# A change to a kernel

A Trainium2 kernel in Tile for eight cores. Each change is traced through the code before it is run; then its result is given, and at the end why.

## The inputs

From the reference program:

~~~python
kernel_name = 'mk_seq_preln_d1_jaxref_r2_0fa339'
~~~

The reference program's inputs, by name, type and shape, before any split over the cores:

~~~text
L0_attn_x: bfloat16 [2, 4096, 512]
L0_attn_ln_gamma: bfloat16 [512]
L0_attn_ln_beta: bfloat16 [512]
L0_attn_W_in: bfloat16 [2048, 512]
L0_attn_conv_w: bfloat16 [1024, 1, 4]
L0_attn_conv_b: bfloat16 [1024]
L0_attn_A_log: bfloat16 [1024, 16]
L0_attn_D_param: bfloat16 [1024]
L0_attn_W_xproj: bfloat16 [33, 1024]
L0_attn_W_dt: bfloat16 [1024, 33]
L0_attn_b_dt: bfloat16 [1024]
L0_attn_W_out: bfloat16 [512, 1024]
L0_ffn_cond: bfloat16 [4, 2048, 256]
L0_ffn_mask: bfloat16 [4, 2048]
L0_ffn_W_shared: bfloat16 [512, 512]
L0_ffn_W_expert: bfloat16 [512, 512]
L0_ffn_W_gate: bfloat16 [512, 7]
L0_ffn_bias: bfloat16 [512]
~~~

## The kernel

This version passes the check below. Lines that stand in the diff are not repeated here, as marked.

~~~python
from concourse import mybir
import concourse.bass as bass
DT = mybir.dt
ALU = mybir.AluOpType
ACTF = mybir.ActivationFunctionType
AX = mybir.AxisListType
BF = DT.bfloat16
FP = DT.float32
T = 512
NCH = 8
NS = 16
EPS = 1e-5
CH4 = ("core_b", "hbm")
def input_shard_spec():
    return {
        "L0_attn_conv_w": (CH4, None, None),
        "L0_attn_conv_b": (CH4,),
        "L0_attn_A_log": (CH4, None),
        "L0_attn_D_param": (CH4,),
        "L0_attn_W_dt": (CH4, None),
        "L0_attn_b_dt": (CH4,),
        "L0_attn_W_xproj": (None, CH4),
        "L0_attn_W_out": (None, CH4),
    }
def kernel(tc, ins, outs):
    nc = tc.nc
    V, S, G, PE = nc.vector, nc.scalar, nc.gpsimd, nc.tensor
    x_in = ins["L0_attn_x"]
    out = outs[0]
    pid = nc.partition_id()
    b = pid // 4
    q = pid % 4
    xgd = [nc.dram_tensor(f"xgd{c}", [8, 128, 512], BF) for c in range(NCH)]
    cd = [nc.dram_tensor(f"cd{c}", [NS, T], BF) for c in range(NCH)]
    og = [nc.dram_tensor(f"og{c}", [8, 128, 512], BF) for c in range(NCH)]
    import contextlib
    with contextlib.ExitStack() as es:
        cp = es.enter_context(tc.tile_pool(name="const", bufs=1))
        pers = es.enter_context(tc.tile_pool(name="pers", bufs=1))
        wk = es.enter_context(tc.tile_pool(name="wk", bufs=2))
        sm = es.enter_context(tc.tile_pool(name="sm", bufs=4))
        ap_ = es.enter_context(tc.tile_pool(name="ap", bufs=10))
        gp = es.enter_context(tc.tile_pool(name="gp", bufs=3))
# ... lines 44 to 53 stand in the diff
        G.affine_select(out=idf[:], in_=idf[:], pattern=[[-1, 128]], compare_op=ALU.is_equal,
                        fill=0.0, base=0, channel_multiplier=1)
        V.tensor_copy(out=ident[:], in_=idf[:])
        dmat = cp.tile([128, 65], BF, name="dmat")
        V.memset(dmat[:], 0.0)
        for h in range(2):
            hs = slice(h * 64, h * 64 + 64)
            V.tensor_copy(out=dmat[hs, 1:65], in_=idf[hs, hs])
            V.tensor_sub(out=dmat[hs, 0:64], in0=dmat[hs, 0:64], in1=ident[hs, hs])
        drep = cp.tile([128, 65, NS], BF, name="drep")
        V.tensor_copy(out=drep[:], in_=dmat[:].unsqueeze(2).to_broadcast([128, 65, NS]))
        hm = cp.tile([128, 2], FP, name="hm")
# ... lines 66 to 71 stand in the diff
            t = cp.tile(shape, dt, name=name)
            (eng or nc.sync).dma_start(out=t[:], in_=src)
            return t
        def x_own_tile(t, tok):
            nc.sync.dma_start(out=t, in_=x_in[bass.ds(b, 1), tok, :].rearrange("o p f -> (o p) f"))
        def ln_tiles(xts, res, slow):
            n = len(xts)
            mv = sm.tile([128, 4, 2], FP, name="mv")
# ... lines 80 to 89 stand in the diff
                yield
            for i, xt in enumerate(xts):
                xn = wk.tile([128, 512], BF, name="xn")
                V.tensor_scalar(out=xn[:], in0=xt[:], scalar1=mv[:, i, 0:1], scalar2=rs[:, i:i + 1],
                                op0=ALU.subtract, op1=ALU.mult)
# ... lines 95 to 102 stand in the diff
            for j in range(4):
                x_own_tile(t[j][:], slice(c * T + j * 128, c * T + (j + 1) * 128))
            return t
        x0 = x_chunk(0)
        win = wk.tile([128, 4, 512], BF, name="win", tag="wnat", bufs=1)
        W_in = ins["L0_attn_W_in"]
        nc.scalar.dma_start(out=win[:, 0:2, :], in_=W_in[bass.ds(q * 256, 256), :].rearrange("(m p) k -> p m k", p=128))
        nc.scalar.dma_start(out=win[:, 2:4, :], in_=W_in[bass.ds(q * 256 + 1024, 256), :].rearrange("(m p) k -> p m k", p=128))
        gam = load([128, 4], ins["L0_attn_ln_gamma"][:].rearrange("(k p) -> p k", p=128), "gam")
        bet = load([128, 4], ins["L0_attn_ln_beta"][:].rearrange("(k p) -> p k", p=128), "bet")
        cw = load([128, 2, 4], ins["L0_attn_conv_w"][:].rearrange("(m p) o k -> p m (o k)", p=128), "cw")
        cb = load([128, 2], ins["L0_attn_conv_b"][:].rearrange("(m p) -> p m", p=128), "cb")
        al = load([128, 2, NS], ins["L0_attn_A_log"][:].rearrange("(m p) n -> p m n", p=128), "al")
# ... lines 116 to 122 stand in the diff
        def f32(src, shape, name):
            t = cp.tile(shape, FP, name=name)
            V.tensor_copy(out=t[:], in_=src)
            return t
        gamf = f32(gam[:], [128, 4], "gamf")
        cbf = f32(cb[:], [128, 2], "cbf")
        cwf = f32(cw[:], [128, 2, 4], "cwf")
        dpf = f32(dp[:], [128, 2], "dpf")
        bdtf = f32(bdt[:], [128, 2], "bdtf")
        A = cp.tile([128, 2, NS], FP, name="A")
        S.activation(A[:], al[:], ACTF.Exp)
        V.tensor_scalar(out=A[:], in0=A[:], scalar1=-1.0, scalar2=None, op0=ALU.mult)
        Ab = cp.tile([128, 2, NS], FP, name="Ab")
        V.tensor_scalar(out=Ab[:], in0=A[:], scalar1=0.001, scalar2=None, op0=ALU.mult)
        iA = cp.tile([128, 2, NS], FP, name="iA")
        V.tensor_scalar(out=iA[:], in0=A[:], scalar1=1e-8, scalar2=None, op0=ALU.add)
        V.reciprocal(out=iA[:], in_=iA[:])
        iAb = cp.tile([128, 2, NS], BF, name="iAb")
        V.tensor_copy(out=iAb[:], in_=iA[:])
        iAr = cp.tile([128, 2, NS], FP, name="iAr")
        V.tensor_copy(out=iAr[:], in_=iAb[:])
        wt = cp.tile([128, 4, 4, 128], BF, name="wt")
        biasx = cp.tile([128, 4], FP, name="biasx")
        bps = psm.tile([128, 4], FP, name="bps", tag="mm")
        for k in range(4):
            tp = psm.tile([128, 4, 128], BF, name="tp", tag="mm")
            for m in range(4):
                PE.transpose(out=tp[:, m, :], in_=win[:, m, k * 128:(k + 1) * 128], identity=ident[:])
            wraw = wk.tile([128, 4, 128], BF, name="wraw", bufs=1)
            S.copy(wraw[:], tp[:])
            V.tensor_scalar(out=wt[:, k, :, :], in0=wraw[:], scalar1=gamf[:, k:k + 1], scalar2=None, op0=ALU.mult)
            for m in range(4):
                PE.matmul(bps[:, m:m + 1], lhsT=wraw[:, m, :], rhs=bet[:, k:k + 1], start=(k == 0 and m == 0),
                          stop=(k == 3 and m == 3), skip_group_check=True)
        V.tensor_copy(out=biasx[:], in_=bps[:])
        cdg = cp.tile([128, 2, 4, 128], BF, name="cdg")
        idg = cp.tile([128, 2, NS, 128], BF, name="idg")
        for m in range(2):
            for k in range(4):
                V.tensor_scalar(out=cdg[:, m, k, :], in0=ident[:], scalar1=cwf[:, m, k:k + 1], scalar2=None, op0=ALU.mult)
        wxT = cp.tile([128, 2, 33], BF, name="wxT")
        tp = psm.tile([128, 2, 34], BF, name="tpx", tag="mm")
# ... lines 165 to 197 stand in the diff
            PE.transpose(out=tp[:], in_=iAb[:, m, :], identity=ident[:])
            V.tensor_copy(out=iAT[:, m, :], in_=tp[:])
        woT = cp.tile([128, 2, 512], BF, name="woT")
        wsT = cp.tile([128, 4, 512], BF, name="wsT")
        weT = cp.tile([128, 4, 512], BF, name="weT")
        carry = [cp.tile([128, NS], BF, name=f"carry{m}") for m in range(2)]
        def late_weights():
            for m in range(2):
                for n in range(NS):
                    V.tensor_scalar(out=idg[:, m, n, :], in0=ident[:], scalar1=iAr[:, m, n:n + 1], scalar2=None, op0=ALU.mult)
        def ffn_weights():
            for m in range(2):
                tp = psm.tile([128, 4, 128], BF, name="tp", tag="mm")
                for j in range(4):
                    PE.transpose(out=tp[:, j, :], in_=wout[:, j, m * 128:(m + 1) * 128], identity=ident[:])
                S.copy(woT[:, m, :], tp[:].rearrange("p a b -> p (a b)"))
                yield
            for nm, dst in (("L0_ffn_W_shared", wsT), ("L0_ffn_W_expert", weT)):
                src = wk.tile([128, 4, 512], BF, name="wffn", tag="wnat", bufs=1)
                nc.sync.dma_start(out=src[:], in_=ins[nm][:].rearrange("(j p) k -> p j k", p=128))
                for k in range(4):
                    tp = psm.tile([128, 4, 128], BF, name="tp", tag="mm")
                    for j in range(4):
                        PE.transpose(out=tp[:, j, :], in_=src[:, j, k * 128:(k + 1) * 128], identity=ident[:])
                    S.copy(dst[:, k, :], tp[:].rearrange("p a b -> p (a b)"))
# ... lines 223 to 239 stand in the diff
                              in_=xgd[c][bass.ds(b * 4, 4)].rearrange("j p f -> p j f"))
            d["xnT"] = xnT
# ... lines 242 to 247 stand in the diff
            if c == 0:
                V.memset(xpre[:, :, 0:3], 0.0)
            else:
                S.copy(xpre[:, :, 0:3], st[c - 1]["xpre"][:, :, T:T + 3])
            for m in range(2):
# ... lines 253 to 348 stand in the diff
            xs = d["xs"]
            tp = psm.tile([128, 4, 2, 128], BF, name="tp_xT", tag="mm")
# ... lines 351 to 357 stand in the diff
            d["xT"] = xT
# ... lines 359 to 372 stand in the diff
            bT = wk.tile([128, 4, NS], BF, name="bT")
            V.tensor_copy(out=bT[:], in_=psb[:])
            d["crow"] = crow
            yield
            bl = wk.tile([128, NS], BF, name="bl", bufs=3)
            V.tensor_tensor(out=bl[:], in0=drep[:, 64, :], in1=bT[:, 3, :], op=ALU.mult)
            d["bl"] = bl
            bd = wk.tile([128, 4, 65, NS], BF, name="bd")
            d["bd"] = bd
            for i in range(4):
                V.tensor_tensor(out=bd[:, i], in0=drep[:], in1=bT[:, i, :].unsqueeze(1).to_broadcast([128, 65, NS]), op=ALU.mult)
                if i % 2:
# ... lines 385 to 393 stand in the diff
            V.tensor_tensor(out=cbp[:], in0=psb2[:], in1=crow[:], op=ALU.mult)
            xg = wk.tile([128, 2, T], BF, name="xg", bufs=3)
            d["xg"] = xg
            yield
# ... lines 398 to 404 stand in the diff
            t = wk.tile([128, 4, T], BF, name="cbc", bufs=3)
            nc.sync.dma_start(out=t[:].rearrange("p n t -> p (n t)"),
                              in_=cd[c][ng * 4:ng * 4 + 4, :].rearrange("n t -> (n t)").partition_broadcast(128))
            st[c].setdefault("cbc", {})[ng] = t
        SL = [(c, ng, m, k) for c in range(NCH) for ng in range(4) for m in range(2) for k in range(4)]
        NSL = len(SL)
        LA, LW, LAG = 9, 2, 11
        at, wps, gts, cgs = {}, {}, {}, {}
        def emit_a(s):
            c, ng, m, k = SL[s]
            n = ng * 4 + k
            a = ap_.tile([128, T], FP, name="a")
            S.activation(a[:], st[c]["dt"][:, m, :], ACTF.Exp, scale=A[:, m, n:n + 1])
            at[s] = a
        def emit_w(s):
            c, ng, m, k = SL[s]
            n = ng * 4 + k
            d = st[c]
            wp = psw.tile([128, T], FP, name="wp")
            for i in range(8):
                w = 65 if i < 7 else 64
                PE.matmul(wp[:, i * 64:i * 64 + w], lhsT=d["xT"][:, i % 2, i // 2, m, :], rhs=d["bd"][:, i // 2, 0:w, n],
                          start=(i == 0), stop=(i == 7 and c == 0), skip_group_check=True)
            if c > 0:
                p = st[c - 1]
                PE.matmul(wp[:, 0:1], lhsT=p["xT"][:, 1, 3, m, :], rhs=p["bl"][:, n:n + 1],
                          start=False, stop=False, skip_group_check=True)
                PE.matmul(wp[:, 0:1], lhsT=ident[:], rhs=carry[m][:, n:n + 1], start=False, stop=True, skip_group_check=True)
            wps[s] = wp
        def emit_scan(s):
            c, ng, m, k = SL[s]
            n = ng * 4 + k
            g = s // 4
            if k == 0:
                gts[g] = gp.tile([128, 4, T], BF, name="gt")
            gt = gts[g]
            V.tensor_tensor_scan(out=gt[:, k, :], data0=wps.pop(s)[:], data1=at.pop(s)[:],
                                 initial=0.0, op0=ALU.add, op1=ALU.mult)
            if k == 3:
                if c < NCH - 1:
                    G.tensor_copy(out=carry[m][:, ng * 4:ng * 4 + 4], in_=gt[:, :, T - 1])
                cg = gp.tile([128, 4, T], BF, name="cg", bufs=3)
                G.tensor_tensor(out=cg[:], in0=gt[:], in1=st[c]["cbc"][ng][:], op=ALU.mult)
                cgs[g] = cg
                del gts[g]
        def emit_y(s):
            c, ng, m, k = SL[s]
            n = ng * 4 + k
            d = st[c]
            if n == 0:
                d[("yp", m)] = psy.tile([128, T], FP, name=f"yp{m}", bufs=1)
                if m == 0:
                    d["yz"] = wk.tile([128, 2, T], BF, name="yz")
            yp = d[("yp", m)]
            PE.matmul(yp[:], lhsT=idg[:, m, n, :], rhs=cgs[s // 4][:, k, :], start=(n == 0), stop=False)
            if n == NS - 1:
                PE.matmul(yp[:], lhsT=ident[:], rhs=d["xg"][:, m, :], start=False, stop=True)
# ... lines 462 to 487 stand in the diff
            for h in range(2):
                for r in range(4):
# ... lines 490 to 514 stand in the diff
            for k in range(4):
                PE.transpose(out=tp[:, k, :], in_=xf[:, k * 128:(k + 1) * 128], identity=ident[:])
            yield
            xfT = wk.tile([128, 4, 128], BF, name="xfT", bufs=1)
            S.copy(xfT[:], tp[:])
            yield
            pg = psm.tile([128, 7], FP, name="ps_gate", tag="mm")
            for k in range(4):
                PE.matmul(pg[:], lhsT=xfT[:, k, :], rhs=wg[:, k, :], start=(k == 0), stop=(k == 3))
            yield
# ... lines 525 to 539 stand in the diff
            S.copy(sh[:], p1[:])
# ... lines 541 to 562 stand in the diff
                                  in_=og[c][:, h * 64:(h + 1) * 64, :])
            yield
        def run(g):
            for _ in g:
                pass
        es.enter_context(tc.manual_schedule(engines={mybir.EngineType.PE, mybir.EngineType.Activation,
                                                     mybir.EngineType.DVE, mybir.EngineType.Pool}))
        def ln_chunk(c, xts):
            xnT = wk.tile([128, 4, 4, 128], BF, name="xnT", bufs=2)
            run(ln_tiles(xts, [xnT[:, j].rearrange("p a b -> p (a b)") for j in range(4)], 0))
            st[c]["xnT"] = xnT
# ... lines 574 to 579 stand in the diff
        ln_chunk(1, x1)
# ... lines 581 to 586 stand in the diff
        def chain(*gs):
# ... lines 588 to 597 stand in the diff
            p1 = c + 1 < NCH
# ... lines 599 to 641 stand in the diff
                        load_cbc(nxt // 4, nxt % 4)
                if s >= LAG:
                    emit_y(s - LAG)
            if not done:
                print("bg left over", c)
                run(bg)
        for s in range(NSL - LAG, NSL):
            emit_y(s)
        for g in bstream:
            run(g)
        run(be1(NCH - 1))
        run(be2(NCH - 1))
~~~

## The check

Each version is built for the chip and then run in the instruction-level simulator with its race detector on. The run must end, and the outputs must be finite and agree with the reference within bounds. A version can fail by a data race, a semaphore race, a deadlock, NaN or inf, wrong values, a read of memory that it has not written, or a refusal by the build. The simulator fills memory that was never written with NaN and refuses most reads of bytes that still belong to an earlier tile. Tile gives a tile its slot at its first write; tiles of one tag take their slots in the order in which the code first writes them, while other ready work may be reordered; a deadlock over slots is found when the kernel is built. The race detector takes semaphore waits and drains, with what follows from them, as order. Queue order serves between TensorE's matmuls and transposes, except in the row-tile case below; on another engine it does not order a compute instruction's write after an earlier compute instruction's read, whatever the distance. It also counts as data races, when nothing orders them, two engines on one PSUM bank and 32-partition quadrant, reads included; two matmuls from different row tiles of one tiling mode into one bank and quadrant; and two Pool instructions in which different Q7 cores both read or both write the same 16 partitions, the cores being counted from each operand's start partition. A wait on an engine's compute instruction covers its earlier compute instructions. Most reads of SBUF or PSUM bytes last written under another tensor's name are refused, padding included.

## Change 1, to the kernel above

~~~diff
--- before.py
+++ after.py
@@ -44,10 +44,11 @@
         psw = es.enter_context(tc.psum_pool(name="psw", bufs=3))
         psy = es.enter_context(tc.psum_pool(name="psy", bufs=2))
         psm = es.enter_context(tc.psum_pool(name="psm", bufs=3))
-        rvd = [nc.dram_tensor(f"rvd{c}", [128, 8, 256], BF) for c in range(NCH)]
-        recv = rvd
-        g0 = [pers.tile([128, T], BF, name="g0B"), pers.tile([128, T], BF, name="g0C"), pers.tile([8, T], BF, name="g0D")]
-        xpd = [nc.dram_tensor(f"xpd{c}", [8, 33, T], BF) for c in range(NCH)]
+        rvd = [nc.dram_tensor(f"rvd{c}", [128, 8, 256], BF) for c in range(NCH - 1)]
+        rlast = pers.tile([128, 8, 256], BF, name="rlast")
+        recv = rvd + [rlast]
+        xpd = [nc.dram_tensor(f"xpd{c}", [8, 32, T], BF) for c in range(NCH)]
+        xpe = [nc.dram_tensor(f"xpe{c}", [8, 1, T], BF) for c in range(NCH)]
         idf = cp.tile([128, 128], FP, name="idf")
         ident = cp.tile([128, 128], BF, name="ident")
         G.memset(idf[:], 1.0)
@@ -66,6 +67,8 @@
         V.tensor_reduce(out=hm[:], in_=idf[:].rearrange("p (h r) -> p h r", h=2), axis=AX.X, op=ALU.add)
         mhalf = cp.tile([128, 4], FP, name="mhalf")
         V.memset(mhalf[:], -0.5)
+        mone = cp.tile([128, 1], FP, name="mone")
+        V.memset(mone[:], -1.0)
         ones1 = cp.tile([1, 128], BF, name="ones1")
         V.memset(ones1[:], 1.0)
         def load(shape, src, name, eng=None, dt=BF):
@@ -80,10 +83,16 @@
             for i, xt in enumerate(xts):
                 st = sm.tile([128, 6], FP, name="bst")
                 V.bn_stats(out=st[:], in_=xt[:])
+                if slow:
+                    yield
                 V.bn_aggr(out=mv[:, i, :], in_=st[:])
+            if slow:
+                yield
             vv = sm.tile([128, 4], FP, name="vv")
             V.tensor_scalar(out=vv[:, 0:n], in0=mv[:, 0:n, 1], scalar1=1.0 + EPS, scalar2=EPS * EPS,
                             op0=ALU.mult, op1=ALU.add)
+            if slow:
+                yield
             rs = sm.tile([128, 4], FP, name="rs")
             G.tensor_tensor(out=rs[:, 0:n], in0=vv[:, 0:n], in1=mhalf[:, 0:n], op=ALU.pow)
             for _ in range(slow):
@@ -95,8 +104,6 @@
                 tp = psm.tile([128, 4, 128], BF, name="tp", tag="mm")
                 for k in range(4):
                     PE.transpose(out=tp[:, k, :], in_=xn[:, k * 128:(k + 1) * 128], identity=ident[:])
-                if slow:
-                    yield
                 S.copy(res[i], tp[:].rearrange("p a b -> p (a b)"))
         def x_chunk(c):
             t = [wk.tile([128, 512], BF, name="x0", tag="xt", bufs=4) for j in range(4)]
@@ -116,7 +123,9 @@
         dp = load([128, 2], ins["L0_attn_D_param"][:].rearrange("(m p) -> p m", p=128), "dp")
         wdt = load([128, 2, 33], ins["L0_attn_W_dt"][:].rearrange("(m p) k -> p m k", p=128), "wdt")
         bdt = load([128, 2], ins["L0_attn_b_dt"][:].rearrange("(m p) -> p m", p=128), "bdt")
-        wxp = load([33, 256], ins["L0_attn_W_xproj"][:], "wxp")
+        wxp = cp.tile([33, 256], BF, name="wxp")
+        nc.sync.dma_start(out=wxp[0:32, :], in_=ins["L0_attn_W_xproj"][1:33, :])
+        nc.sync.dma_start(out=wxp[32:33, :], in_=ins["L0_attn_W_xproj"][0:1, :])
         wout = load([128, 4, 256], ins["L0_attn_W_out"][:].rearrange("(j p) d -> p j d", p=128), "wout")
         wg = load([128, 4, 7], ins["L0_ffn_W_gate"][:].rearrange("(k p) e -> p k e", p=128), "wg")
         fb = load([1, 512], ins["L0_ffn_bias"][:].rearrange("(o f) -> o f", o=1), "fb")
@@ -165,33 +174,23 @@
         for m in range(2):
             PE.transpose(out=tp[:, m, 0:33], in_=wxp[:, m * 128:(m + 1) * 128], identity=ident[0:33, 0:33])
         V.tensor_copy(out=wxT[:], in_=tp[:, :, 0:33])
-        selF = cp.tile([128, NS], FP, name="selF")
-        V.tensor_reduce(out=selF[:], in_=idf[:].rearrange("p (r n) -> p n r", n=NS), axis=AX.X, op=ALU.add)
-        bp2 = cp.tile([128, 2], FP, name="bp2")
-        V.tensor_reduce(out=bp2[:], in_=idf[:].rearrange("p (h r) -> p h r", h=2), axis=AX.X, op=ALU.add)
-        b82 = cp.tile([8, 2], FP, name="b82")
-        V.tensor_reduce(out=b82[:], in_=idf[0:8, 0:8].rearrange("p (h r) -> p h r", h=2), axis=AX.X, op=ALU.add)
-        pm = cp.tile([128, 1], FP, name="pm")
-        V.tensor_copy(out=pm[:], in_=bp2[:, bass.ds(b, 1)])
-        pm8 = cp.tile([8, 1], FP, name="pm8")
-        V.tensor_copy(out=pm8[:], in_=b82[:, bass.ds(b, 1)])
-        sel = cp.tile([128, NS], BF, name="sel")
-        V.tensor_scalar(out=sel[:], in0=selF[:], scalar1=pm[:, 0:1], scalar2=None, op0=ALU.mult)
-        wdB = cp.tile([128, 2, 128], BF, name="wdB")
-        wdC = cp.tile([128, 2, 128], BF, name="wdC")
-        wd0 = cp.tile([8, 2, 128], BF, name="wd0")
+        sel = cp.tile([128, 32], BF, name="sel")
+        selF = cp.tile([128, 32], FP, name="selF")
+        V.tensor_reduce(out=selF[:], in_=idf[:].rearrange("p (r n) -> p n r", n=32), axis=AX.X, op=ALU.add)
+        V.tensor_copy(out=sel[:], in_=selF[:])
+        wdBC = cp.tile([128, 2, 128], BF, name="wdBC")
+        wd0 = cp.tile([4, 2, 128], BF, name="wd0")
         for m in range(2):
-            for o, dst in ((1, wdB), (17, wdC)):
-                rep = wk.tile([128, 8, NS], BF, name="rep", bufs=1)
-                V.tensor_copy(out=rep[:], in_=wdt[:, m, o:o + NS].unsqueeze(1).to_broadcast([128, 8, NS]))
-                tp = psm.tile([128, 128], BF, name="tpw", tag="mm")
-                PE.transpose(out=tp[:], in_=rep[:].rearrange("p r n -> p (r n)"), identity=ident[:])
-                V.tensor_scalar(out=dst[:, m, :], in0=tp[:], scalar1=pm[:, 0:1], scalar2=None, op0=ALU.mult)
-            rep0 = wk.tile([128, 8], BF, name="rep0")
-            V.tensor_copy(out=rep0[:], in_=wdt[:, m, 0:1].to_broadcast([128, 8]))
-            tp = psm.tile([8, 128], BF, name="tpw0", tag="mm")
+            rep = wk.tile([128, 4, 32], BF, name="rep", bufs=1)
+            V.tensor_copy(out=rep[:], in_=wdt[:, m, 1:33].unsqueeze(1).to_broadcast([128, 4, 32]))
+            tp = psm.tile([128, 128], BF, name="tpw", tag="mm")
+            PE.transpose(out=tp[:], in_=rep[:].rearrange("p r n -> p (r n)"), identity=ident[:])
+            V.tensor_copy(out=wdBC[:, m, :], in_=tp[:])
+            rep0 = wk.tile([128, 4], BF, name="rep0")
+            V.tensor_copy(out=rep0[:], in_=wdt[:, m, 0:1].to_broadcast([128, 4]))
+            tp = psm.tile([4, 128], BF, name="tpw0", tag="mm")
             PE.transpose(out=tp[:], in_=rep0[:], identity=ident[:])
-            V.tensor_scalar(out=wd0[:, m, :], in0=tp[:], scalar1=pm8[:, 0:1], scalar2=None, op0=ALU.mult)
+            V.tensor_copy(out=wd0[:, m, :], in_=tp[:])
         iAT = cp.tile([NS, 2, 128], BF, name="iAT")
         for m in range(2):
             tp = psm.tile([NS, 128], BF, name="tpi", tag="mm")
@@ -223,17 +222,22 @@
                     yield
         cc = es.enter_context(tc.collective(
             replica_groups=[list(range(8))],
-            shared_outs=[t[:] for t in recv + g0 + xgd[1:] + xpd[1:] + og], sems=4 * NCH))
+            shared_outs=[t[:] for t in recv + xgd[2:] + xpd + xpe + og], sems=4 * NCH))
         sems = cc.sems
         st = [dict() for _ in range(NCH)]
+        hold = [False]
         def fe0(c):
             d = st[c]
             xt = wk.tile([128, 512], BF, name="xt", tag="xt", bufs=4)
             nc.sync.dma_start(out=xt[:], in_=x_in[bass.ds(b, 1), bass.ds(q * 128 + c * T, 128), :].rearrange("o p f -> (o p) f"))
+            yield
+            yield
             yield
             snd = wk.tile([128, 512], BF, name="xsnd", bufs=1)
             yield from ln_tiles([xt], [snd[:]], 6)
             n = cc.remote_dma_broadcast_einops(xgd[c][:], snd[:], remote_sem=sems[4 * c], repeat="R p f -> S R p f")
+            for _ in range(4):
+                yield
             cc.wait_inc(sems[4 * c], n, acquire=[xgd[c][:]])
             xnT = wk.tile([128, 4, 4, 128], BF, name="xnT", bufs=2)
             nc.sync.dma_start(out=xnT[:].rearrange("p j k t -> p j (k t)"),
@@ -242,6 +246,8 @@
             yield
         def in_proj_x(c):
             d = st[c]
+            while "xnT" not in d:
+                yield
             xnT = d["xnT"]
             xpre = wk.tile([128, 2, T + 3], BF, name="xpre", bufs=2)
             d["xpre"] = xpre
@@ -253,96 +259,74 @@
                 ps = psm.tile([128, T], FP, name="ps_in", tag="mm")
                 for k in range(4):
                     PE.matmul(ps[:], lhsT=wt[:, k, m, :], rhs=xnT[:, :, k, :], start=(k == 0), stop=(k == 3))
-                yield
+                    if k % 2:
+                        yield 0.53
                 S.activation(xpre[:, m, 3:T + 3], ps[:], ACTF.Identity, bias=biasx[:, m:m + 1])
-            yield
         def act_group(c1, c2):
-            jobs = []
-            fins = []
+            hold[0] = True
             if c1 is not None:
-                d1 = st[c1]
-                dtt = wk.tile([128, 2, T], FP, name="dtt")
-                d1["dt"] = dtt
-                gB, gC, gD = d1["g"]
-                def mk_dt(m):
-                    def pe():
-                        ps = psm.tile([128, T], FP, name="ps_dt", tag="mm")
-                        PE.matmul(ps[:], lhsT=wdB[:, m, :], rhs=gB[:], start=True, stop=False)
-                        PE.matmul(ps[:], lhsT=wdC[:, m, :], rhs=gC[:], start=False, stop=False)
-                        PE.matmul(ps[:], lhsT=wd0[:, m, :], rhs=gD[:], start=False, stop=True)
-                        return ps
-                    def act(ps):
-                        S.activation(dtt[:, m, :], ps[:], ACTF.Softplus, bias=bdtf[:, m:m + 1])
-                    return pe, act
-                def fin():
-                    V.tensor_scalar(out=dtt[:], in0=dtt[:], scalar1=0.001, scalar2=None, op0=ALU.add)
-                fins.append(fin)
-                jobs += [mk_dt(0), mk_dt(1)]
+                dtt = st[c1]["dt"]
+                S.activation(dtt[:], dtt[:], ACTF.Softplus)
             if c2 is not None:
-                d2 = st[c2]
-                xs = wk.tile([128, 2, T], BF, name="xs", bufs=3)
-                zs = wk.tile([128, 2, T], BF, name="zs", bufs=4)
-                d2["xs"], d2["zs"] = xs, zs
-                def mk_cv(m):
-                    def pe():
-                        ps = psm.tile([128, T], FP, name="ps_cv", tag="mm")
-                        for k in range(4):
-                            PE.matmul(ps[:], lhsT=cdg[:, m, k, :], rhs=d2["xpre"][:, m, k:k + T], start=(k == 0), stop=(k == 3))
-                        return ps
-                    def act(ps):
-                        S.activation(xs[:, m, :], ps[:], ACTF.Silu, bias=cbf[:, m:m + 1])
-                    return pe, act
-                def mk_z(m):
-                    def pe():
-                        ps = psm.tile([128, T], FP, name="ps_z", tag="mm")
-                        for k in range(4):
-                            PE.matmul(ps[:], lhsT=wt[:, k, 2 + m, :], rhs=d2["xnT"][:, :, k, :], start=(k == 0), stop=(k == 3))
-                        return ps
-                    def act(ps):
-                        S.activation(zs[:, m, :], ps[:], ACTF.Silu, bias=biasx[:, 2 + m:3 + m])
-                    return pe, act
-                jobs += [mk_cv(0), mk_cv(1), mk_z(0), mk_z(1)]
-            fl = []
-            na = 0
-            for i, (pe, act) in enumerate(jobs):
-                fl.append(pe())
-                if len(fl) - na == 2:
-                    jobs[na][1](fl[na])
-                    na += 1
-                yield "hold" if na else None
-            while na < len(jobs):
-                jobs[na][1](fl[na])
-                na += 1
-            yield
-            for f in fins:
-                f()
+                xs, zs = st[c2]["xs"], st[c2]["zs"]
+                S.activation(xs[:], xs[:], ACTF.Silu)
+                S.activation(zs[:], zs[:], ACTF.Silu)
+            hold[0] = False
+            if c1 is not None:
+                yield
+                yield
+                V.tensor_scalar(out=dtt[:], in0=dtt[:], scalar1=0.001, scalar2=None, op0=ALU.add)
+        def pre_dt(c):
+            d = st[c]
+            dtt = wk.tile([128, 2, T], FP, name="dtt")
+            d["dt"] = dtt
+            g, gD = d["g"]
+            for m in range(2):
+                ps = psm.tile([128, T], FP, name="ps_dt", tag="mm")
+                PE.matmul(ps[:], lhsT=wdBC[:, m, :], rhs=g[:], start=True, stop=False)
+                PE.matmul(ps[:], lhsT=wd0[:, m, :], rhs=gD[:], start=False, stop=True)
+                yield 0.53
+                S.activation(dtt[:, m, :], ps[:], ACTF.Identity, bias=bdtf[:, m:m + 1])
+        def pre_xz(c):
+            d = st[c]
+            xs = wk.tile([128, 2, T], BF, name="xs", bufs=3)
+            zs = wk.tile([128, 2, T], BF, name="zs", bufs=4)
+            d["xs"], d["zs"] = xs, zs
+            for m in range(2):
+                ps = psm.tile([128, T], FP, name="ps_cv", tag="mm")
+                for k in range(4):
+                    PE.matmul(ps[:], lhsT=cdg[:, m, k, :], rhs=d["xpre"][:, m, k:k + T], start=(k == 0), stop=(k == 3))
+                    if k % 2:
+                        yield 0.53
+                S.activation(xs[:, m, :], ps[:], ACTF.Identity, bias=cbf[:, m:m + 1])
+            for m in range(2):
+                ps = psm.tile([128, T], FP, name="ps_z", tag="mm")
+                for k in range(4):
+                    PE.matmul(ps[:], lhsT=wt[:, k, 2 + m, :], rhs=d["xnT"][:, :, k, :], start=(k == 0), stop=(k == 3))
+                    if k % 2:
+                        yield 0.53
+                S.activation(zs[:, m, :], ps[:], ACTF.Identity, bias=biasx[:, 2 + m:3 + m])
         def xproj(c):
             d = st[c]
             xs = d["xs"]
             ps = psm.tile([33, T], FP, name="ps_xp", tag="mm")
             for m in range(2):
                 PE.matmul(ps[:], lhsT=wxT[:, m, :], rhs=xs[:, m, :], start=(m == 0), stop=(m == 1))
-            yield
+            yield 0.53
             xpb = wk.tile([33, T], BF, name="xpb", bufs=1)
             S.copy(xpb[:], ps[:])
             sem = sems[4 * c + 1]
-            if c == 0:
-                d["g"] = g0
-                n = 0
-                for t, lo, hi in ((g0[0], 1, 17), (g0[1], 17, 33), (g0[2], 0, 1)):
-                    n += cc.remote_dma_broadcast_einops(t[:], xpb[lo:hi, :], remote_sem=sem, repeat="R p f -> S (R p) f")
-                cc.wait_inc(sem, n, acquire=[t[:] for t in g0])
-            else:
-                n = cc.remote_dma_broadcast_einops(xpd[c][:], xpb[:], remote_sem=sem, repeat="R p f -> S R p f")
-                cc.wait_inc(sem, n, acquire=[xpd[c][:]])
-                gb = wk.tile([128, T], BF, name="gb")
-                gc = wk.tile([128, T], BF, name="gc")
-                gd = wk.tile([8, T], BF, name="gd")
-                d["g"] = [gb, gc, gd]
-                for r in range(8):
-                    nc.sync.dma_start(out=gb[r * 16:r * 16 + 16, :], in_=xpd[c][r, 1:17, :])
-                    nc.sync.dma_start(out=gc[r * 16:r * 16 + 16, :], in_=xpd[c][r, 17:33, :])
-                nc.sync.dma_start(out=gd[:], in_=xpd[c][:, 0, :])
+            n = cc.remote_dma_broadcast_einops(xpd[c][:], xpb[0:32, :], remote_sem=sem, repeat="R p f -> S R p f")
+            n += cc.remote_dma_broadcast_einops(xpe[c][:], xpb[32:33, :], remote_sem=sem, repeat="R p f -> S R p f")
+            if c > 0:
+                for _ in range(4):
+                    yield
+            cc.wait_inc(sem, n, acquire=[xpd[c][:], xpe[c][:]])
+            g = wk.tile([128, T], BF, name="g")
+            gd = wk.tile([4, T], BF, name="gd")
+            d["g"] = [g, gd]
+            nc.sync.dma_start(out=g[:], in_=xpd[c][bass.ds(b * 4, 4)].rearrange("r n t -> (r n) t"))
+            nc.sync.dma_start(out=gd[:], in_=xpe[c][bass.ds(b * 4, 4)].rearrange("r n t -> (r n) t"))
             yield
         def x_tr(c):
             d = st[c]
@@ -351,7 +335,7 @@
             for i in range(4):
                 for m in range(2):
                     PE.transpose(out=tp[:, i, m, :], in_=xs[:, m, i * 128:(i + 1) * 128], identity=ident[:])
-            yield
+            yield 0.6
             xT = wk.tile([128, 2, 4, 2, 128], BF, name="xT", bufs=3)
             for h in range(2):
                 S.activation(xT[:, h], tp[:], ACTF.Copy, scale=hm[:, h:h + 1])
@@ -359,14 +343,14 @@
             yield
         def fe2(c):
             d = st[c]
-            gB, gC, gD = d["g"]
+            g, gD = d["g"]
             psc = psm.tile([NS, T], FP, name="ps_c", tag="mm")
-            PE.matmul(psc[:], lhsT=sel[:], rhs=gC[:], start=True, stop=True)
+            PE.matmul(psc[:], lhsT=sel[:, 16:32], rhs=g[:], start=True, stop=True)
             psb = psm.tile([128, 4, NS], FP, name="ps_bt", tag="mm")
             for i in range(4):
-                PE.matmul(psb[:, i, :], lhsT=gB[:, i * 128:(i + 1) * 128], rhs=sel[:], start=True, stop=True,
+                PE.matmul(psb[:, i, :], lhsT=g[:, i * 128:(i + 1) * 128], rhs=sel[:, 0:16], start=True, stop=True,
                           skip_group_check=True)
-            yield
+            yield 0.4
             crow = wk.tile([NS, T], BF, name="crow", bufs=1)
             S.copy(crow[:], psc[:])
             nc.sync.dma_start(out=cd[c][:], in_=crow[:])
@@ -385,9 +369,9 @@
                     yield
         def fe3(c):
             d = st[c]
-            gB = d["g"][0]
+            g = d["g"][0]
             psb2 = psm.tile([NS, T], FP, name="ps_b", tag="mm")
-            PE.matmul(psb2[:], lhsT=sel[:], rhs=gB[:], start=True, stop=True)
+            PE.matmul(psb2[:], lhsT=sel[:, 0:16], rhs=g[:], start=True, stop=True)
             yield
             crow = d["crow"]
             cbp = wk.tile([NS, T], BF, name="cbp", bufs=1)
@@ -398,7 +382,7 @@
             for m in range(2):
                 ps = psm.tile([128, T], FP, name="ps_g", tag="mm")
                 PE.matmul(ps[:], lhsT=iAT[:, m, :], rhs=cbp[:], start=True, stop=True)
-                yield
+                yield 0.27
                 V.scalar_tensor_tensor(out=xg[:, m, :], in0=ps[:], scalar=dpf[:, m:m + 1], in1=d["xs"][:, m, :],
                                        op0=ALU.add, op1=ALU.mult)
         def load_cbc(c, ng):
@@ -462,26 +446,38 @@
                 V.tensor_tensor(out=d["yz"][:, m, :], in0=yp[:], in1=d["zs"][:, m, :], op=ALU.mult)
         def be1(c):
             d = st[c]
-            snd = wk.tile([128, 8, 4, 64], BF, name="snd", bufs=1)
+            snd = wk.tile([128, 8, 4, 64], BF, name="snd", tag="wnat", bufs=1)
             for j in range(4):
                 ps = psm.tile([128, T], FP, name="ps_o", tag="mm")
                 for m in range(2):
                     PE.matmul(ps[:], lhsT=woT[:, m, j * 128:(j + 1) * 128], rhs=d["yz"][:, m, :], start=(m == 0), stop=(m == 1))
-                S.copy(snd[:, :, j, :], ps[:].rearrange("p (s t) -> p s t", s=8))
-                yield
+                if c == NCH - 1 and j % 2:
+                    V.tensor_copy(out=snd[:, :, j, :], in_=ps[:].rearrange("p (s t) -> p s t", s=8))
+                else:
+                    S.copy(snd[:, :, j, :], ps[:].rearrange("p (s t) -> p s t", s=8))
+                yield 0.53
             n = cc.remote_dma_broadcast_einops(recv[c][:], snd[:].rearrange("p s j t -> p s (j t)"), remote_sem=sems[4 * c + 2],
                                                rearrange="R p S f -> S p R f")
-            cc.wait_inc(sems[4 * c + 2], n, acquire=[recv[c][:]])
+            d["n2"] = n
             yield
         def be2(c):
             d = st[c]
-            xr = wk.tile([128, 512], BF, name="xr", bufs=1)
+            fast = c == NCH - 1
+            xr = wk.tile([128, 512], BF, name="xr", bufs=2)
             for h in range(2):
                 nc.sync.dma_start(out=xr[h * 64:(h + 1) * 64, :], in_=x_in[h, bass.ds(pid * 64 + c * T, 64), :])
-            rt = wk.tile([128, 8, 256], BF, name="rt", bufs=1)
-            nc.sync.dma_start(out=rt[:], in_=recv[c][:])
-            for _ in range(6):
-                yield
+            yield
+            yield
+            yield
+            cc.wait_inc(sems[4 * c + 2], d["n2"], acquire=[recv[c][:]])
+            if fast:
+                rt = rlast
+            else:
+                rt = wk.tile([128, 8, 256], BF, name="rt", bufs=1)
+                nc.sync.dma_start(out=rt[:], in_=recv[c][:])
+            yield
+            yield
+            yield
             rv = rt[:].rearrange("p r (j t) -> p r j t", j=4)
             ps = psm.tile([128, 512], FP, name="ps_x2", tag="mm")
             PE.matmul(ps[:], lhsT=ident[:], rhs=xr[:], start=True, stop=False, skip_group_check=True)
@@ -490,25 +486,27 @@
                     for j in range(4):
                         PE.matmul(ps[h * 64:(h + 1) * 64, j * 128:(j + 1) * 128], lhsT=rv[:, h * 4 + r, j, :], rhs=ident[:],
                                   start=False, stop=(h == 1 and r == 3 and j == 3), skip_group_check=True)
-            yield
-            yield
+                    if r % 2:
+                        yield 0.53
             x2 = wk.tile([128, 512], FP, name="x2", bufs=1)
             s1 = sm.tile([128, 1], FP, name="s1")
             S.activation(x2[:], ps[:], ACTF.Identity, accum_out=s1[:])
             yield
             nmu = sm.tile([128, 1], FP, name="nmu")
-            V.tensor_scalar(out=nmu[:], in0=s1[:], scalar1=-1.0 / 512, scalar2=None, op0=ALU.mult)
+            SE = V if fast else G
+            SE.tensor_scalar(out=nmu[:], in0=s1[:], scalar1=-1.0 / 512, scalar2=None, op0=ALU.mult)
+            yield
             yield
             jk = wk.tile([128, 512], BF, name="jk", bufs=1)
             s2 = sm.tile([128, 1], FP, name="s2")
             S.activation(jk[:], x2[:], ACTF.Square, bias=nmu[:], accum_out=s2[:])
             yield
             vv = sm.tile([128, 1], FP, name="vv2")
-            V.tensor_scalar(out=vv[:], in0=s2[:], scalar1=1.0 / 512, scalar2=EPS, op0=ALU.mult, op1=ALU.add)
+            SE.tensor_scalar(out=vv[:], in0=s2[:], scalar1=1.0 / 512, scalar2=EPS, op0=ALU.mult, op1=ALU.add)
             rs = sm.tile([128, 1], FP, name="rs2")
             G.tensor_tensor(out=rs[:], in0=vv[:], in1=mhalf[:, 0:1], op=ALU.pow)
             xf = wk.tile([128, 512], BF, name="xf", bufs=1)
-            G.tensor_scalar(out=xf[:], in0=x2[:], scalar1=nmu[:, 0:1], scalar2=rs[:, 0:1], op0=ALU.add, op1=ALU.mult)
+            SE.tensor_scalar(out=xf[:], in0=x2[:], scalar1=nmu[:, 0:1], scalar2=rs[:, 0:1], op0=ALU.add, op1=ALU.mult)
             for _ in range(5):
                 yield
             tp = psm.tile([128, 4, 128], BF, name="tp", tag="mm")
@@ -525,15 +523,19 @@
             lg = sm.tile([128, 8], FP, name="lg")
             V.memset(lg[:, 7:8], -3.0e38)
             V.tensor_copy(out=lg[:, 0:7], in_=pg[:])
+            yield
             m8 = sm.tile([128, 8], FP, name="m8")
             V.max(out=m8[:], in_=lg[:])
+            yield
             nm = sm.tile([128, 1], FP, name="nm")
-            V.tensor_scalar(out=nm[:], in0=m8[:, 0:1], scalar1=-1.0, scalar2=None, op0=ALU.mult)
+            SE.tensor_scalar(out=nm[:], in0=m8[:, 0:1], scalar1=-1.0, scalar2=None, op0=ALU.mult)
             p1 = psm.tile([128, 512], FP, name="ps_sh", tag="mm")
             for k in range(4):
                 PE.matmul(p1[:], lhsT=xfT[:, k, :], rhs=wsT[:, k, :], start=(k == 0), stop=False)
+                if k == 1:
+                    yield 0.53
             PE.matmul(p1[:], lhsT=ones1[:], rhs=fb[:], start=False, stop=True)
-            yield
+            yield 0.8
             e2 = sm.tile([128, 2], FP, name="e2")
             S.activation(e2[:], m8[:, 0:2], ACTF.Exp, bias=nm[:])
             sh = wk.tile([128, 512], FP, name="sh", bufs=1)
@@ -541,22 +543,28 @@
             G.tensor_tensor(out=sh[:], in0=sh[:], in1=x2[:], op=ALU.add)
             yield
             den = sm.tile([128, 1], FP, name="den")
-            V.tensor_add(out=den[:], in0=e2[:, 0:1], in1=e2[:, 1:2])
-            V.reciprocal(out=den[:], in_=den[:])
+            SE.tensor_tensor(out=den[:], in0=e2[:, 0:1], in1=e2[:, 1:2], op=ALU.add)
             ew = sm.tile([128, 2], FP, name="ew")
-            V.tensor_scalar(out=ew[:], in0=e2[:], scalar1=den[:, 0:1], scalar2=None, op0=ALU.mult)
+            if fast:
+                V.reciprocal(out=den[:], in_=den[:])
+                V.tensor_scalar(out=ew[:], in0=e2[:], scalar1=den[:, 0:1], scalar2=None, op0=ALU.mult)
+            else:
+                G.tensor_tensor(out=den[:], in0=den[:], in1=mone[:], op=ALU.pow)
+                G.tensor_scalar(out=ew[:], in0=e2[:], scalar1=den[:, 0:1], scalar2=None, op0=ALU.mult)
             wsum = sm.tile([128, 1], FP, name="wsum")
-            V.tensor_add(out=wsum[:], in0=ew[:, 0:1], in1=ew[:, 1:2])
+            SE.tensor_tensor(out=wsum[:], in0=ew[:, 0:1], in1=ew[:, 1:2], op=ALU.add)
             yield
             p2 = psm.tile([128, 512], FP, name="ps_ex", tag="mm")
             for k in range(4):
                 PE.matmul(p2[:], lhsT=xfT[:, k, :], rhs=weT[:, k, :], start=(k == 0), stop=(k == 3))
-            yield
-            yield
+                if k == 1:
+                    yield 0.53
+            yield 0.53
             ot = wk.tile([128, 512], BF, name="ot")
             V.scalar_tensor_tensor(out=ot[:], in0=p2[:], scalar=wsum[:, 0:1], in1=sh[:], op0=ALU.mult, op1=ALU.add)
-            yield
             n = cc.remote_dma_broadcast_einops(og[c][:], ot[:], remote_sem=sems[4 * c + 3], repeat="R p f -> S R p f")
+            for _ in range(4):
+                yield
             cc.wait_inc(sems[4 * c + 3], n, acquire=[og[c][:]])
             for h in range(2):
                 nc.sync.dma_start(out=out[h, c * T:(c + 1) * T, :].rearrange("(r p) f -> r p f", r=8),
@@ -574,6 +582,7 @@
         ln_chunk(0, x0)
         x1 = x_chunk(1)
         run(in_proj_x(0))
+        run(pre_xz(0))
         run(act_group(None, 0))
         run(xproj(0))
         late_weights()
@@ -581,6 +590,8 @@
         run(in_proj_x(1))
         run(x_tr(0))
         run(fe2(0))
+        run(pre_dt(0))
+        run(pre_xz(1))
         run(act_group(0, 1))
         for ng in range(3):
             load_cbc(0, ng)
@@ -588,10 +599,7 @@
             for g in gs:
                 if g is not None:
                     yield from g
-        cur = [0]
-        def until(j):
-            while cur[0] < j:
-                yield
+        credit = 0.0
         next_a = next_w = 0
         bstream = []
         for c in range(NCH):
@@ -599,43 +607,51 @@
             p2 = c + 2 < NCH
             bg = chain(fe3(0) if c == 0 else None,
                        xproj(1) if c == 0 else None,
-                       fe0(2) if c == 0 else None,
                        fe2(c + 1) if p1 else None,
                        x_tr(c + 1) if p1 else None,
                        in_proj_x(c + 2) if p2 else None,
                        fe3(c + 1) if p1 else None,
+                       pre_dt(c + 1) if p1 else None,
+                       pre_xz(c + 2) if p2 else None,
                        act_group(c + 1 if p1 else None, c + 2 if p2 else None) if p1 else None,
-                       xproj(c + 2) if p2 else None,
-                       fe0(c + 3) if c + 3 < NCH else None)
+                       xproj(c + 2) if p2 else None)
             if c == 0:
+                bstream.append(chain(fe0(2), fe0(3)))
                 bstream.append(ffn_weights())
-            hold = False
+            elif c + 3 < NCH:
+                bstream.append(fe0(c + 3))
+            hold[0] = False
             done = False
             for j in range(32):
                 s = c * 32 + j
-                cur[0] = j
                 if j == LAG + 1 and c > 0:
                     bstream.append(chain(be1(c - 1), be2(c - 1)))
                 while next_w < NSL and next_w <= s + LW and (next_w // 32 == c or j >= 32 - LW):
                     emit_w(next_w)
                     next_w += 1
-                if not hold or next_a <= s:
+                if not hold[0] or next_a <= s:
                     while next_a < NSL and next_a <= s + LA:
                         emit_a(next_a)
                         next_a += 1
-                for _ in range(2 if c == 0 else 1):
-                    if not done:
+                used = 0.0
+                for g in list(bstream):
+                    for _ in range(2 if c in (0, NCH - 1) else 1):
                         try:
-                            hold = next(bg) == "hold"
+                            used += next(g) or 0.0
                         except StopIteration:
-                            done = True
-                            hold = False
+                            bstream.remove(g)
+                            break
+                credit = min(credit - used + (1.2 if c == 0 else 0.62), 1.0)
+                while not done and credit > 0:
+                    try:
+                        v = next(bg)
+                    except StopIteration:
+                        done = True
+                        break
+                    if v is None:
+                        break
+                    credit -= v
                 emit_scan(s)
-                for g in list(bstream):
-                    try:
-                        next(g)
-                    except StopIteration:
-                        bstream.remove(g)
                 if j % 8 == 7:
                     nxt = c * 4 + j // 8 + 3
                     if nxt < NCH * 4:
~~~

### Trace

1. The diff, hunk by hunk.
- Pools: `rvd` now has 7 DRAM buffers. SBUF `rlast` [128,8,256] is the last receive buffer. `g0` goes, `xpd` becomes 32 rows, and `xpe` is added.
- `mone` is added, and `ln_tiles` gets more yields and loses one.
- `wxp` is loaded in two DMAs with its rows rotated.
- `sel`, `wdBC` and `wd0` replace the masked versions.
- `shared_outs` is edited, and `fe0` gets yields.
- `in_proj_x` polls for `xnT` and yields costs.
- `act_group` is split into `pre_dt`, `pre_xz` and in-place activations.
- `xproj`, `fe2` and `fe3` use one `g` and a `gD`.
- `be1` puts `snd` under tag `wnat` and drops its wait. `be2` does that wait, and uses GpSimd or VectorE through `SE`.
- The prologue gains `pre_xz` and `pre_dt`. The main loop paces `bg` by a credit.

2. Row rotation. `wxp[0:32]` gets source rows 1..32 and `wxp[32:33]` gets row 0, so xproj rows 0..31 are B and C and row 32 is dt. `g` has partitions (r n), r=4, n=32. `wdt[:, m, 1:33]` repeated 4 times gives the same order. `sel[p,n]` is 1 where p%32==n, so `sel[:, 0:16]` sums B and `sel[:, 16:32]` sums C. `bass.ds(b*4,4)` picks the four cores of the batch. The algebra closes.

3. Exchange. Both sends of chunk c add to `sems[4*c+1]`, `n` is the sum, and one wait acquires `xpd[c]` and `xpe[c]` before `g` and `gd` are read. `fe0` runs for 2..7, which matches `xgd[2:]`; chunk 1 uses `ln_chunk(1, x1)`. `d["n2"]` is set in `be1` before `be2` waits on it. `rlast` is acquired by that wait before `rt = rlast` is read.

4. Tag `wnat`: `snd` is 8*4*64 = 2048 bf16, the size of `win`. `ffn_weights` has 10 yields at two per j in chunk 0, so its `wffn` tiles come before `be1(0)` at chunk 1, j=12.

5. GpSimd operands through `SE`, among them `s1`, `s2`, `x2`, `m8` and `e2`, are all in SBUF. PSUM `pg` and `p2` stay with VectorE. Legal.

6. PSUM tag `mm`, three slots. Can tiles held open over yields fill them? In chunk 2, as paced in step 8, `ps_cv` opens at j=12 and stays open to j=18. `p2` opens at j=13 and is read at j=15. Each `ps_o` is copied out before its yield, so the third slot comes free each time. Allocation is by free slot, so no cycle shows here.

7. Does `emit_a` see a finished `dt`? It issues `next_a <= s + LA`, LA=9, so at j=23 of chunk c it emits s=(c+1)*32, which reads `st[c+1]["dt"]`. `pre_dt` has only stored the Identity result there; Softplus comes in `act_group`, and +0.001 two yields later. Nothing makes `emit_a` wait: `hold[0]` is set and cleared with no yield between, so it is always False there. Pacing alone decides.
Costs of `bg` (N is a bare yield, which breaks the loop): fe2 0.4,N,N,N; x_tr 0.6,N; in_proj_x 4×0.53; fe3 N,N,0.27,0.27; pre_dt 2×0.53; pre_xz 8×0.53; act_group N,N. Credit gains 0.62 per j, capped at 1.0, less what `bstream` used.
Chunk 1, starting at credit 1.0: in_proj_x at j=4,5; fe3 at j=6..8; pre_dt's first yield at j=8 leaves -0.07. At j=9, 0.55 pays pre_dt's second and the first of pre_xz. Two more follow at j=10,11. `be1(0)` takes 0.53 at each of j=12..15, so pre_xz steps 4..8 fall at j=15..19. `act_group` starts at j=20, yields again at j=21, and adds 0.001 at j=22. It is just in time.

8. Chunk 2 also carries the tail of the previous backend. The chain `be1`,`be2` has 40 yields at one per j. Counting from j=12 as step 0: 0..3 are 0.53, 11..14 are 0.53, 29 is 0.53, 30 is 0.8, 33 and 34 are 0.53. Steps 20..39 fall in the next chunk at j=0..19, so extra use is 0.53 at j=9, 0.8 at j=10, and 0.53 at j=13 and 14, on top of `be1(1)` at j=12..15.
- j=0..8 go as in chunk 1: credit -0.07 after pre_dt's first yield.
- j=9: -0.07-0.53+0.62 = 0.02, pre_dt's second, -0.51.
- j=10: -0.69. j=11: -0.07.
- j=12: 0.02, pre_xz step 1, -0.51.
- j=13: use 1.06, -0.95. j=14: -1.39. j=15: -1.30. j=16: -0.68. j=17: -0.06.
- j=18: 0.56, steps 2 and 3, -0.50.
- j=19..22: one step each, 4..7, ending at -0.14.
- j=23: `emit_a(96)` is issued before any `bg` step.
At j=24 credit is 0.04 and step 8 runs, leaving -0.49. j=25 and 26 stay below zero because `be2` takes 0.53 each. At j=27 credit is 0.31, and only then does `act_group(3, 4)` issue Softplus on `dtt`.

9. So s=96..100 compute `exp(A * dt)` from the pre-activation `dt`, and s=101,102 at j=28,29 from a `dt` still without 0.001. The key exists, since `pre_dt` set `d["dt"]`, so no build error appears. Tile orders the later in-place Softplus after those reads, so there is no race: the order is kept, and it is the wrong one. Chunks 3..6 load `bstream` alike.

10. What do the values become? Where softplus was positive, the raw dt may be about zero or negative. Then `a` is near or above 1 instead of below, and the scan over 512 tokens no longer decays. Strongly negative raw dt could overflow fp32, but the biases are not shown. The same holds for how small the state term is next to the residual, which is the one way the error could hide.

11. Weighing. Data layout, semaphores and operands close. The riskiest new access is `emit_a` on `dt`, and it does not close from chunk 2 on: the order is fixed at build time, so it holds on every schedule. The forecast is finite but wrong outputs, with overflow less likely and a PSUM slot cycle less likely still.

Verdict before the run: it gives wrong values (chance of passing: 22 in 100).

### Result

The version produced NaN or inf.

~~~text
concourse.bass_interp.WorkerFailure: Worker process crashed during simulation: 1 (exit code 1), 2 (exit code 1), 3 (exit code 1), 4 (exit code 1), 5 (exit code 1), 6 (exit code 1), 7 (exit code 1), 8 (exit code 1)
Worker 1 raised bass_rust.NonfiniteError: gt_2863 has 100 nonfinite elements, 19.53125%
(The other workers' errors are in this exception's `raised`, and on stderr.)
~~~

## Trying a fix

Steps 7 to 9 found it: `gt_2863`, with 100 nonfinite elements (19.53125%), is a scan tile fed by `exp(A * dt)` of unfinished `dt`; negative values times negative `A` overflow. The repair must publish `dt` only once finished and make `emit_a` wait for that.

~~~diff
--- before.py
+++ after.py
@@ -266,5 +266,5 @@
             hold[0] = True
             if c1 is not None:
-                dtt = st[c1]["dt"]
+                dtt = st[c1]["dtp"]
                 S.activation(dtt[:], dtt[:], ACTF.Softplus)
             if c2 is not None:
@@ -277,8 +277,9 @@
                 yield
                 V.tensor_scalar(out=dtt[:], in0=dtt[:], scalar1=0.001, scalar2=None, op0=ALU.add)
+                st[c1]["dt"] = dtt
         def pre_dt(c):
             d = st[c]
             dtt = wk.tile([128, 2, T], FP, name="dtt")
-            d["dt"] = dtt
+            d["dtp"] = dtt
             g, gD = d["g"]
             for m in range(2):
@@ -631,5 +632,5 @@
                     next_w += 1
                 if not hold[0] or next_a <= s:
-                    while next_a < NSL and next_a <= s + LA:
+                    while next_a < NSL and next_a <= s + LA and "dt" in st[SL[next_a][0]]:
                         emit_a(next_a)
                         next_a += 1
~~~

The key `dt` now appears only after Softplus and the addition of 0.001, so no exponential can be emitted earlier. Late work is finished by `run(bg)` before the next chunk's first scan, and the catch-up needs at most ten `a` tiles, which is what the pool holds. The remaining risk is a race in chunks that the first failure hid, or rounding of the stored pre-activations; both look smaller than the fault cured. Chance of passing: 80 in 100.

The patched version passed the check.

The pass confirms that building `a` only from finished `dt` cures the fault; it does not show which chunk's `dt` overflowed, and the patched version was not run on a chip. The patch also covers chunk 0's late add. It gives up part of the `emit_a` lookahead where `act_group` comes late. The guard `if not hold[0] or next_a <= s` still stands and is always true; it could go.

## Why change 1 failed

The rule comes from the code: `emit_a` may read `st[c]["dt"]` only after Softplus and the 0.001 add. Tile orders accesses as the code emits them, so it cannot supply a pass that is emitted later.

Before the change, `dt` came from PSUM through Softplus directly, and `act_group` yielded `"hold"`, which kept `emit_a` back while its activations were issued.

On a chip this harms too: the wrong order is fixed in the instruction stream, and the same arithmetic runs there.

The trace in hindsight. Steps 7 to 9 reached the cause. Step 10 went wrong with "Strongly negative raw dt could overflow fp32": strongly negative values are not needed. `V.tensor_tensor_scan` with `op1=ALU.mult` in `emit_scan` multiplies by the factor at each of T = 512 tokens, so, for a term of order one, an average exponent near 0.173 (88.7/512) is enough. Step 10 itself said that the scan no longer decays, yet did not compute that figure. Step 11 then ranked overflow below finite wrong values.

The biases are not printed, so the sign could not be proved beforehand; but Softplus exists because raw dt can be negative, and the product made overflow the better forecast.

Step 9's "Chunks 3..6 load `bstream` alike" does not carry the fault into chunk 6. There `p2` is false, so `in_proj_x` and `pre_xz` are absent and `act_group` starts by about j=7, in time. So step 11's "from chunk 2 on" is false for chunk 6, and it misses chunk 0: by the same count `act_group` starts there at j=21 and adds 0.001 in the `bg` step of j=23, after `emit_a(32)` at that j, so s=32 already reads `dt` without 0.001. The patched version closes that case too, since its key appears after the add.

To carry over. When a change splits an activation into an early store and a later in-place pass, check that readers wait for the pass and not just for a dictionary key set at the early store or for a pacing count. If the early value feeds a multiplying scan, estimate the product over all tokens before choosing between wrong values and overflow.
